# A change to a kernel

A Trainium2 kernel in Tile for eight cores. Each change is traced through the code before it is run; then its result is given, and at the end why.

## The inputs

From the reference program:

~~~python
kernel_name = 'mk_flamingo_gated_d1_seqx_r2_1efce2'
~~~

The reference program's inputs, by name, type and shape, before any split over the cores:

~~~text
x: bfloat16 [16, 100, 512]
ctx_1024: bfloat16 [16, 722, 512]
g_xattn: bfloat16 [1]
g_ffn: bfloat16 [1]
L0_xattn_w_sim: bfloat16 [1536]
L0_xattn_b_sim: bfloat16 [1]
L0_xattn_W_qv: bfloat16 [2048, 512]
L0_xattn_b_qv: bfloat16 [512]
L0_ffn_q_w: bfloat16 [512, 512]
L0_ffn_q_b: bfloat16 [512]
L0_ffn_k_w: bfloat16 [512, 256]
L0_ffn_k_b: bfloat16 [256]
L0_ffn_v_w: bfloat16 [512, 256]
L0_ffn_v_b: bfloat16 [256]
L0_ffn_o_w: bfloat16 [512, 512]
L0_ffn_o_b: bfloat16 [512]
L0_ffn_router_w: bfloat16 [512, 8]
L0_ffn_router_b: bfloat16 [8]
L0_ffn_w1: bfloat16 [8, 512, 1024]
L0_ffn_b1: bfloat16 [8, 1024]
L0_ffn_w2: bfloat16 [8, 1024, 512]
L0_ffn_b2: bfloat16 [8, 512]
~~~

## The kernel

This version passes the check below. Lines that stand in the diff are not repeated here, as marked.

~~~python
import concourse.bass as bass
import concourse.tile as tile
from concourse import mybir
from concourse.kernels.custom_comms.operand import get_peer_info
from concourse.libnrt import ArmIdentity
BF = mybir.dt.bfloat16
F32 = mybir.dt.float32
AF = mybir.ActivationFunctionType
ALU = mybir.AluOpType
AX = mybir.AxisListType
ET_ = mybir.EngineType
CORES = ("core_a", "core_b", "hbm")
# ... lines 13 to 19 stand in the diff
    nc = tc.nc
    out = outs[0]
    V, S, G, P = nc.vector, nc.scalar, nc.gpsimd, nc.tensor
    D = nc.sync.dma_start
    with tc.sbuf_pool(name="sb", bufs=1) as sb, tc.psum_pool(name="ps", bufs=1) as psp:
# ... lines 25 to 33 stand in the diff
        V.memset(ones[:], 1.0)
        ident = t("ident", [128, 128])
        identf = t("identf", [128, 128], F32)
        V.memset(ident[:], 0.0)
        V.memset(identf[:], 0.0)
        for idt in (ident, identf):
            G.affine_select(out=idt[:], in_=idt[:], compare_op=ALU.not_equal, fill=1.0, base=0,
# ... lines 41 to 47 stand in the diff
        for b in range(2):
            va = t(f"vaug{b}", [T, 16, 17])
            G.memset(va[:], 1.0)
            vaug.append(va)
        lom = t("lom", [128, 1], F32)
        pidx = t("pidx", [128, 1], mybir.dt.int32)
        G.iota(pidx[:], pattern=[[0, 1]], base=0, channel_multiplier=1)
        V.tensor_scalar(out=pidx[:], in0=pidx[:], scalar1=4, scalar2=1, op0=ALU.logical_shift_right, op1=ALU.bitwise_and)
        V.tensor_copy(out=lom[:], in_=pidx[:])
# ... lines 57 to 78 stand in the diff
        D(out=kwc[:], in_=ins["L0_ffn_k_w"].rearrange("(k p) n -> p k n", p=128))
        for u in range(2):
            D(out=line[0:1, QBO:QBO + 512].rearrange("o (h u c) -> o h u c", u=2, c=16)[:, :, u, :],
              in_=ins["L0_ffn_q_b"].rearrange("(o h c) -> o h c", o=1, c=32)[:, :, 0:16])
            D(out=line[0:1, KBO:KBO + 512].rearrange("o (h u c) -> o h u c", u=2, c=16)[:, :, u, :],
              in_=ins["L0_ffn_k_b"].rearrange("(o h c) -> o h c", o=1, c=16))
        vw = t("vw", [128, 4, 256])
        D(out=vw[:], in_=ins["L0_ffn_v_w"].rearrange("(k p) n -> p k n", p=128))
        D(out=line[0:1, VBO:VBO + 256], in_=row2(ins["L0_ffn_v_b"]))
        ow = t("ow", [128, 2, 512])
        D(out=ow[:], in_=ins["L0_ffn_o_w"][0:256, :].rearrange("(k p) n -> p k n", p=128))
        rw = t("rw", [128, 4, 8])
        D(out=rw[:], in_=ins["L0_ffn_router_w"].rearrange("(k p) n -> p k n", p=128))
        D(out=line[0:1, RBO:RBO + 8], in_=row2(ins["L0_ffn_router_b"]))
        rows2 = t("rows2", [68, 128])
        D(out=rows2[0:4, :], in_=ins["L0_ffn_o_b"].rearrange("(r c) -> r c", c=128))
        D(out=rows2[4:68, :], in_=ins["L0_ffn_b1"].rearrange("e (r c) -> (e r) c", c=128))
        b2_sb = t("b2_sb", [8, 512])
        D(out=b2_sb[:], in_=ins["L0_ffn_b2"][:, :])
        def load_expert(e, nm):
            w1 = sb.tile([128, 4, 1024], BF, name=f"w1_{nm}", tag="w1", bufs=5)
            D(out=w1[:], in_=ins["L0_ffn_w1"][e].rearrange("(k p) n -> p k n", p=128))
            w2 = sb.tile([128, 8, 512], BF, name=f"w2_{nm}", tag="w2", bufs=5)
            D(out=w2[:], in_=ins["L0_ffn_w2"][e].rearrange("(k p) n -> p k n", p=128))
            return w1, w2
        W2C, W3C = 4, 8
        OB, B1 = 0, 4
        cols = t("cols", [128, 12], F32)
        colsb = t("colsb", [128, 4])
        cols2 = t("cols2", [128, 68], F32)
        tg = t("tg", [128, 4], F32)
        def junk(n):
            for _ in range(n):
                pj = bank("junk", [128, 512])
                P.matmul(pj[:], lhsT=ones[:, 0:128], rhs=ones[:, 0:512], start=True, stop=True)
        def ln_stats(src, nm):
            st = t(f"st_{nm}", [T, 6], F32)
            mv = t(f"mv_{nm}", [T, 2], F32)
            V.bn_stats(out=st[:], in_=src)
            V.bn_aggr(out=mv[:], in_=st[:])
            rs = t(f"rs_{nm}", [T, 1], F32)
            V.tensor_scalar(out=rs[:], in0=mv[:, 1:2], scalar1=1e-5, scalar2=None, op0=ALU.add)
            G.tensor_tensor(out=rs[:], in0=rs[:], in1=mhalf[0:T, :], op=ALU.pow)
# ... lines 122 to 134 stand in the diff
        def enc_tr(b):
            pt = bank(f"encp{b}", [128, 4, T], BF)
            for k in range(4):
                P.transpose(pt[:, k, :], enc[b][:, k * 128:(k + 1) * 128], ident[0:T, 0:T])
            for k in range(4):
                if k < 2:
                    V.tensor_scalar(out=encS[b][:, k], in0=pt[:, k], scalar1=cols[:, W3C + k:W3C + k + 1],
                                    scalar2=cols[:, W2C + k:W2C + k + 1], op0=ALU.mult, op1=ALU.add)
                else:
# ... lines 144 to 149 stand in the diff
            for tt in (2 * q, 2 * q + 1):
                n = 128 if tt < 5 else 82
                o = (tt % 2) * 128
                for k in range(4):
# ... lines 154 to 168 stand in the diff
                n = 128 if tt < 5 else 82
                P.transpose(pe[0:n, tt, :], En[b][:, tt * 128:tt * 128 + n], ident[0:T, 0:T])
            V.tensor_copy(out=ET[b][:, 0:3, :], in_=pe[:, 0:3, :])
            S.copy(out=ET[b][:, 3:5, :], in_=pe[:, 3:5, :])
            S.copy(out=ET[b][0:82, 5, :], in_=pe[0:82, 5, :])
        def hq_mm(b):
            ph = bank(f"hqp{b}", [128, 4, T])
            for k in range(4):
# ... lines 177 to 189 stand in the diff
            pr = bank(f"rt{b}", [T, 1])
            for k in range(4):
                P.matmul(pr[:], lhsT=encT[b][:, k, :], rhs=colsb[:, k:k + 1], start=k == 0, stop=k == 3)
            V.tensor_scalar(out=m[b][:], in0=nm[b][:], scalar1=-1.0, scalar2=tg[0:T, 2:3], op0=ALU.mult, op1=ALU.add)
            V.tensor_tensor(out=r[b][:], in0=pr[:], in1=m[b][:], op=ALU.add)
            V.tensor_copy(out=rb[b][:], in_=r[b][:].to_broadcast([T, 128]))
        ecol = pair("ecol", [T, 1])
        def prow_mm(b):
            prow = bank(f"rrow{b}", [128, T])
            P.matmul(prow[:], lhsT=rb[b][:], rhs=identf[0:T, 0:T], start=True, stop=True)
            nR = t(f"nR{b}", [128, 1], F32)
            V.tensor_reduce(out=nR[:], in_=prow[:], axis=AX.X, op=ALU.max, negate=True)
            S.activation(out=ecol[b][:], in_=r[b][:], func=AF.Exp, bias=nR[0:T, :])
        def hc_mm(b):
            phc = bank(f"hcp{b}", [128, 5])
            for k in range(4):
                P.matmul(phc[:, k:k + 1], lhsT=enc[b][:, k * 128:(k + 1) * 128], rhs=ecol[b][:], start=True, stop=True)
            P.matmul(phc[:, 4:5], lhsT=ones[0:T, 0:128], rhs=ecol[b][:], start=True, stop=True)
            rS = t(f"rS{b}", [128, 1], F32)
# ... lines 209 to 237 stand in the diff
        QT, KT, mT = pair("QT", [128, 4, T]), pair("KT", [128, 4, T]), t("mT", [128, 4, 2, T])
        aoT = pair("aoT", [128, 2, T])
        nm16 = pair("nm16_", [T, 4, 4])
        psts, EA, aon = ([[None] * 4 for _ in range(2)] for _ in range(3))
        def dup():
            for u in range(2):
                if u:
                    G.tensor_copy(out=qd[:, :, :, 1, :], in_=qd[:, :, :, 0, :])
                G.tensor_copy(out=kd[:, :, :, u, :], in_=kwc[:].rearrange("p k (h c) -> p k h c", c=16))
        def hs_tr(b):
            pt = bank(f"hsp{b}", [128, 4, T], BF)
            for k in range(4):
                P.transpose(pt[:, k, :], hss[b][:, k * 128:(k + 1) * 128], ident[0:T, 0:T])
            S.copy(out=hsT[b][:, 0:2, :], in_=pt[:, 0:2, :])
            V.tensor_copy(out=hsT[b][:, 2:4, :], in_=pt[:, 2:4, :])
        def q_mm(b):
            pq = bank(f"pq{b}", [128, 4, T])
            for tt in range(4):
                P.matmul(pq[:, tt], lhsT=line[:, QBO + tt * 128:QBO + (tt + 1) * 128], rhs=ones[:, 0:T], start=True, stop=False)
                for k in range(4):
                    P.matmul(pq[:, tt], lhsT=qd[:, k, 4 * tt:4 * tt + 4].rearrange("p h u c -> p (h u c)"), rhs=hsT[b][:, k, :], start=False, stop=k == 3)
            qhi = t(f"qhi{b}", [128, 4, T])
            S.copy(out=qhi[:], in_=pq[:])
            V.scalar_tensor_tensor(out=QT[b][:], in0=qhi[:], scalar=lom[:], in1=pq[:], op0=ALU.mult, op1=ALU.add)
        def k_mm(b):
            pk = bank(f"pk{b}", [128, 4, T])
            for tt in range(4):
                P.matmul(pk[:, tt], lhsT=line[:, KBO + tt * 128:KBO + (tt + 1) * 128], rhs=ones[:, 0:T], start=True, stop=False)
                for k in range(4):
                    P.matmul(pk[:, tt], lhsT=kd[:, k, 4 * tt:4 * tt + 4].rearrange("p h u c -> p (h u c)"), rhs=hsT[b][:, k, :], start=False, stop=k == 3)
            S.copy(out=KT[b][:], in_=pk[:])
        def v_mm(b):
            pv = bank(f"pv{b}", [T, 256])
            P.matmul(pv[:], lhsT=ones[:, 0:T], rhs=line[:, VBO:VBO + 256], start=True, stop=False)
# ... lines 272 to 304 stand in the diff
                for tt in range(4):
                    h = 4 * tt + a
                    P.matmul(pao[:, h, :], lhsT=EA[b][a][:, tt, :], rhs=vaug[b][:, h, :], start=True, stop=True)
            rec = t(f"rec{b}", [T, 16], F32)
            V.reciprocal(out=rec[:], in_=pao[:, :, 16])
            aon[b] = t(f"aon{b}", [T, 256])
            V.tensor_tensor(out=aon[b][:].rearrange("p (h c) -> p h c", c=16), in0=pao[:, :, 0:16], in1=rec[:].unsqueeze(2).to_broadcast([T, 16, 16]), op=ALU.mult)
        def ao_tr(b):
            pa = bank(f"aoTp{b}", [128, 2, T], BF)
            for k in range(2):
                P.transpose(pa[:, k, :], aon[b][:, k * 128:(k + 1) * 128], ident[0:T, 0:T])
            V.tensor_copy(out=aoT[b][:], in_=pa[:])
        def pm_mm(b):
            for hf in range(2):
                pm = bank(f"pm{b}{hf}", [128, 2, T])
                for u in range(2):
                    tt = 2 * hf + u
                    for k in range(2):
                        P.matmul(pm[:, u], lhsT=ow[:, k, tt * 128:(tt + 1) * 128], rhs=aoT[b][:, k, :], start=k == 0, stop=k == 1)
                for u in range(2):
                    tt = 2 * hf + u
                    if hf == 0:
                        S.activation(out=mT[:, tt, b, :], in_=pm[:, u], func=AF.Identity, bias=cols2[:, OB + tt:OB + tt + 1])
                    else:
                        V.tensor_scalar(out=mT[:, tt, b, :], in0=pm[:, u], scalar1=cols2[:, OB + tt:OB + tt + 1], scalar2=None, op0=ALU.add)
        comb = pair("comb", [T, 8])
        cb = t("cb", [128, 8, 2, T])
        combT = pair("combT", [8, T])
        def router(b):
            pl = bank(f"pl{b}", [T, 8])
# ... lines 335 to 350 stand in the diff
        def cb_mm(b, e0):
            pcb = bank(f"pcb{b}{e0}", [128, 4, T])
            for u in range(4):
                P.matmul(pcb[:, u, :], lhsT=comb[b][:, e0 + u:e0 + u + 1].to_broadcast([T, 128]), rhs=ident[0:T, 0:T], start=True, stop=True)
            V.tensor_copy(out=cb[:, e0:e0 + 4, b, :], in_=pcb[:])
        def combt_mm(b):
            pct = bank(f"pct{b}", [8, T], BF)
            P.transpose(pct[:], comb[b][:], ident[0:T, 0:T])
            V.tensor_copy(out=combT[b][:], in_=pct[:])
# ... lines 360 to 366 stand in the diff
                acc_mm(b, dt_, b2_sb[:, dt_ * 128:(dt_ + 1) * 128], combT[b][:], False)
        pend = []
        def drain_one(last=()):
            w2, f, hw, bs = pend.pop(0)
            for b in bs:
                for dt_ in range(4):
                    acc_mm(b, dt_, w2[:, f, dt_ * 128:(dt_ + 1) * 128], hw[:, b - bs[0], :], b in last)
        def h1_mm(nm_, w1, e, f, bs):
            nb = len(bs)
            p1 = bank(f"h{nm_}_{f}", [128, nb, T])
# ... lines 377 to 383 stand in the diff
            hw = sb.tile([128, 2, T], BF, name=f"hw{nm_}_{f}", tag="hw", bufs=6)
            V.tensor_tensor(out=hw[:, 0:nb, :], in0=g1[:, 0:nb, :], in1=cb[:, e, bs[0]:bs[0] + nb, :], op=ALU.mult)
# ... lines 386 to 399 stand in the diff
            colp = bank("colp", [128, 12], BF)
# ... lines 401 to 428 stand in the diff
            v_mm(0)
# ... lines 430 to 511 stand in the diff
        rows_out = out.rearrange("(r b) t d -> t b r d", r=8)
        with tc.collective(replica_groups=[list(range(8))], shared_outs=[every[:]], sems=2) as cc:
            cc.wait_entry_barrier(synchronizes=[every[:]])
            for arm in tc.SwitchCoreId([ET_.Pool, ET_.SP], n=128):
                rk = arm.logical % 8
                dst = place[arm.logical - rk]
                if rk:
                    peer = get_peer_info(arm.pa, dst)
                    for b in range(2):
                        cc.remote_dma(every[:, b, rk, :], mine[b][:], remote_sem=cc.sems[b], pid=peer.peer_pid,
                                      routing_id=peer.peer_routing_id, dma_engine_mask=peer.peer_dma_mask)
                else:
                    n = sum(bin(get_peer_info(place[arm.logical + q], dst).peer_dma_mask).count("1") for q in range(1, 8))
                    for b in range(2):
                        D(out=rows_out[:, b, 0:1], in_=mine[b][:].unsqueeze(1))
                        cc.wait_inc(cc.sems[b], n, acquire=[every[:, b]], block_collective=True)
                        D(out=rows_out[:, b, 1:8], in_=every[:, b, 1:8, :])
~~~

## The check

Each version is built for the chip and then run in the instruction-level simulator with its race detector on. The run must end, and the outputs must be finite and agree with the reference within bounds. A version can fail by a data race, a semaphore race, a deadlock, NaN or inf, wrong values, a read of memory that it has not written, or a refusal by the build. The simulator fills memory that was never written with NaN and refuses most reads of bytes that still belong to an earlier tile. Tile gives a tile its slot at its first write; tiles of one tag take their slots in the order in which the code first writes them, while other ready work may be reordered; a deadlock over slots is found when the kernel is built.

## Change 1, to the kernel above

~~~diff
--- before.py
+++ after.py
@@ -13,7 +13,7 @@
 T = 100
 L = 722
 NE = 8
-SOLO = 3
+SOLO = 1
 def input_shard_spec():
     return {"x": (CORES, None, None), "ctx_1024": (CORES, None, None)}
 def kernel(tc, ins, outs):
@@ -25,9 +25,7 @@
         def t(name, shape, dt=BF):
             return sb.tile(shape, dt, name=name)
         def bank(name, shape, dt=F32):
-            return psp.tile(shape, dt, name=name, tag="w", bufs=4)
-        def bank2(name, shape):
-            return psp.tile(shape, F32, name=name, tag="d", bufs=2)
+            return psp.tile(shape, dt, name=name, tag="w", bufs=8)
         def row2(ap):
             return ap.rearrange("(o c) -> o c", o=1)
         ones = t("ones", [128, 512])
@@ -41,7 +39,7 @@
                             pattern=[[-1, 128]], channel_multiplier=1)
         mhalf = t("mhalf", [128, 1], F32)
         V.memset(mhalf[:], -0.5)
-        BQ, QBO, KBO, VBO, RBO, GO, LW = 0, 512, 1024, 1536, 1792, 1800, 1804
+        BQ, QBO, KBO, VBO, RBO, LW = 0, 512, 1024, 1536, 1792, 1800
         line = t("line", [128, LW])
         G.memset(line[:], 0.0)
         vaug = []
@@ -57,22 +55,24 @@
         V.tensor_scalar(out=lom[:], in0=lom[:], scalar1=-1.0, scalar2=None, op0=ALU.mult)
         x_sb = [t(f"x{b}", [T, 512]) for b in range(2)]
         D(out=x_sb[0][:], in_=ins["x"][0])
+        D(out=x_sb[1][:], in_=ins["x"][1])
         rows = t("rows", [12, 128])
+        grow = t("grow", [1, 4])
+        S.dma_start(out=grow[:, 0:1], in_=row2(ins["g_xattn"]))
+        S.dma_start(out=grow[:, 1:2], in_=row2(ins["g_ffn"]))
         S.dma_start(out=rows[:], in_=ins["L0_xattn_w_sim"].rearrange("(r c) -> r c", c=128))
         ctx_sb = [t(f"ctx{b}", [128, 6, 512]) for b in range(2)]
         def load_ctx(b):
             D(out=ctx_sb[b][:, 0:5, :], in_=ins["ctx_1024"][b, 0:640, :].rearrange("(p t) d -> p t d", t=5))
             D(out=ctx_sb[b][0:82, 5, :], in_=ins["ctx_1024"][b, 640:722, :])
         load_ctx(0)
-        D(out=x_sb[1][:], in_=ins["x"][1])
         D(out=line[0:1, BQ:BQ + 512], in_=row2(ins["L0_xattn_b_qv"]))
-        D(out=line[0:1, GO:GO + 1], in_=row2(ins["g_xattn"]))
-        D(out=line[0:1, GO + 1:GO + 2], in_=row2(ins["g_ffn"]))
-        D(out=line[0:1, GO + 2:GO + 3], in_=row2(ins["L0_xattn_b_sim"]))
+        D(out=grow[:, 2:3], in_=row2(ins["L0_xattn_b_sim"]))
         wqv = sb.tile([128, 16, 512], BF, name="wqv", tag="big")
         for i in range(4):
+            if i == 1:
+                load_ctx(1)
             D(out=wqv[:, 4 * i:4 * i + 4, :], in_=ins["L0_xattn_W_qv"][512 * i:512 * i + 512, :].rearrange("(k p) n -> p k n", p=128))
-        load_ctx(1)
         qw = t("qw", [128, 4, 512])
         D(out=qw[:], in_=ins["L0_ffn_q_w"].rearrange("(k p) n -> p k n", p=128))
         kwc = t("kwc", [128, 4, 256])
@@ -122,13 +122,15 @@
             return mv, rs
         def pair(name, shape, dt=BF):
             return [t(f"{name}{b}", shape, dt) for b in range(2)]
-        encT, encS, hqT, ehqT, ehcT, hsT = (pair(n, [128, 4, T]) for n in ("encT", "encS", "hqT", "ehqT", "ehcT", "hsT"))
+        encT, encS, encG, hqT, ehqT, ehcT, hsT = (pair(n, [128, 4, T]) for n in ("encT", "encS", "encG", "hqT", "ehqT", "ehcT", "hsT"))
         enc = pair("enc", [T, 512])
         ctxT = pair("ctxT", [128, 4, L])
-        nm, m, rsum, rinv, r = (pair(n, [T, 1], F32) for n in ("nm", "m", "rsum", "rinv", "r"))
+        nm, m, rinv, r = (pair(n, [T, 1], F32) for n in ("nm", "m", "rinv", "r"))
+        nmh, rsum = pair("nmh", [T, 2], F32), pair("rsum", [T, 2], F32)
         E, En = pair("E", [T, L]), pair("En", [T, L])
         ET = pair("ET", [128, 6, T])
-        sims, ys, x2s, bases, hss = ([None] * 2 for _ in range(5))
+        sims = [[None] * 2 for _ in range(2)]
+        ys, x2s, bases, hss = ([None] * 2 for _ in range(4))
         def do_enc(b):
             mv, rs = ln_stats(x_sb[b][:], f"x{b}")
             V.tensor_scalar(out=enc[b][:], in0=x_sb[b][:], scalar1=mv[:, 0:1], scalar2=rs[:], op0=ALU.subtract, op1=ALU.mult)
@@ -144,6 +146,8 @@
                     S.activation(out=encS[b][:, k], in_=pt[:, k], func=AF.Identity, scale=cols[:, W3C + k:W3C + k + 1],
                                  bias=cols[:, W2C + k:W2C + k + 1])
             S.copy(out=encT[b][:], in_=pt[:])
+        def enc_gate(b):
+            V.tensor_scalar(out=encG[b][:], in0=encT[b][:], scalar1=tg[:, 0:1], scalar2=None, op0=ALU.mult)
         def ctx_group(b, q):
             wdt = 256 if q < 2 else 210
             pc = bank(f"ctxp{b}_{q}", [128, 4, 256], BF)
@@ -154,15 +158,18 @@
                     P.transpose(pc[:, k, o:o + n], ctx_sb[b][0:n, tt, k * 128:(k + 1) * 128], ident[0:n, 0:n])
             V.tensor_copy(out=ctxT[b][:, 0:2, q * 256:q * 256 + wdt], in_=pc[:, 0:2, 0:wdt])
             S.copy(out=ctxT[b][:, 2:4, q * 256:q * 256 + wdt], in_=pc[:, 2:4, 0:wdt])
-        def sim_mm(b):
-            sims[b] = bank2(f"sim{b}", [T, 2, 512])
-            for h in range(2):
-                for k in range(4):
-                    P.matmul(sims[b][:, h, 0:361], lhsT=encS[b][:, k, :], rhs=ctxT[b][:, k, h * 361:(h + 1) * 361], start=k == 0, stop=k == 3)
-            V.tensor_reduce(out=nm[b][:], in_=sims[b][:, :, 0:361], axis=AX.XY, op=ALU.max, negate=True)
-            S.activation(out=E[b][:].rearrange("p (h c) -> p h c", h=2), in_=sims[b][:, :, 0:361], func=AF.Exp, bias=nm[b][:], accum_out=rsum[b][:])
-            V.reciprocal(out=rinv[b][:], in_=rsum[b][:])
-            V.tensor_scalar(out=En[b][:], in0=E[b][:], scalar1=rinv[b][:], scalar2=None, op0=ALU.mult)
+        def sim_mm(b, h):
+            sims[b][h] = bank(f"sim{b}{h}", [T, 361])
+            for k in range(4):
+                P.matmul(sims[b][h][:], lhsT=encS[b][:, k, :], rhs=ctxT[b][:, k, h * 361:(h + 1) * 361], start=k == 0, stop=k == 3)
+            V.tensor_reduce(out=nmh[b][:, h:h + 1], in_=sims[b][h][:], axis=AX.X, op=ALU.max, negate=True)
+            if h == 1:
+                V.tensor_tensor(out=nm[b][:], in0=nmh[b][:, 0:1], in1=nmh[b][:, 1:2], op=ALU.min)
+                for u in range(2):
+                    S.activation(out=E[b][:, u * 361:(u + 1) * 361], in_=sims[b][u][:], func=AF.Exp, bias=nm[b][:], accum_out=rsum[b][:, u:u + 1])
+                V.tensor_tensor(out=rinv[b][:], in0=rsum[b][:, 0:1], in1=rsum[b][:, 1:2], op=ALU.add)
+                V.reciprocal(out=rinv[b][:], in_=rinv[b][:])
+                V.tensor_scalar(out=En[b][:], in0=E[b][:], scalar1=rinv[b][:], scalar2=None, op0=ALU.mult)
         def et_mm(b):
             pe = bank(f"ETp{b}", [128, 6, T], BF)
             for tt in range(6):
@@ -177,13 +184,14 @@
                 for tt in range(6):
                     n = 128 if tt < 5 else 82
                     P.matmul(ph[:, k, :], lhsT=ctx_sb[b][0:n, tt, k * 128:(k + 1) * 128], rhs=ET[b][0:n, tt, :], start=tt == 0, stop=tt == 5)
-            S.copy(out=hqT[b][:], in_=ph[:])
-            V.tensor_tensor(out=ehqT[b][:], in0=ph[:], in1=encT[b][:], op=ALU.mult)
+            S.activation(out=hqT[b][:], in_=ph[:], func=AF.Copy, scale=tg[:, 0:1])
+            V.tensor_tensor(out=ehqT[b][:], in0=ph[:], in1=encG[b][:], op=ALU.mult)
         def gates():
             gp = bank("gp", [128, 3])
-            P.matmul(gp[:], lhsT=ones[:, 0:128], rhs=line[:, GO:GO + 3], start=True, stop=True)
+            P.matmul(gp[:], lhsT=ones[0:1, 0:128], rhs=grow[:, 0:3], start=True, stop=True)
             S.activation(out=tg[:, 0:2], in_=gp[:, 0:2], func=AF.Tanh)
             V.tensor_copy(out=tg[:, 2:3], in_=gp[:, 2:3])
+            V.tensor_scalar(out=line[0:1, BQ:BQ + 512], in0=line[0:1, BQ:BQ + 512], scalar1=tg[0:1, 0:1], scalar2=None, op0=ALU.mult)
             V.tensor_scalar(out=tg[:, 3:4], in0=tg[:, 1:2], scalar1=0.3, scalar2=None, op0=ALU.mult)
         rb = pair("rb", [T, 128], F32)
         def r_mm(b):
@@ -209,29 +217,31 @@
             V.reciprocal(out=rS[:], in_=phc[:, 4:5])
             hc = t(f"hc{b}", [128, 4], F32)
             V.tensor_scalar(out=hc[:], in0=phc[:, 0:4], scalar1=rS[:], scalar2=None, op0=ALU.mult)
-            V.tensor_tensor(out=ehcT[b][:], in0=encT[b][:], in1=hc[:].unsqueeze(2).to_broadcast([128, 4, T]), op=ALU.mult)
+            V.tensor_tensor(out=ehcT[b][:], in0=encG[b][:], in1=hc[:].unsqueeze(2).to_broadcast([128, 4, T]), op=ALU.mult)
         def y_part(b, part, kidx, stop=False):
             for k in range(4):
                 P.matmul(ys[b][:], lhsT=part[b][:, k, :], rhs=wqv[:, kidx + k, :], start=False, stop=stop and k == 3)
         def y_begin(b):
             ys[b] = bank(f"y{b}", [T, 512])
-            P.matmul(ys[b][:], lhsT=ones[:, 0:T], rhs=line[:, BQ:BQ + 512], start=True, stop=False)
-            y_part(b, encT, 0)
+            P.matmul(ys[b][:], lhsT=ident[0:T, 0:T], rhs=x_sb[b][:], start=True, stop=False)
+            P.matmul(ys[b][:], lhsT=ones[:, 0:T], rhs=line[:, BQ:BQ + 512], start=False, stop=False)
+            y_part(b, encG, 0)
         def x2_ln(b):
-            x2 = t(f"x2_{b}", [T, 512], F32)
-            V.scalar_tensor_tensor(out=x2[:], in0=ys[b][:], scalar=tg[0:T, 0:1], in1=x_sb[b][:], op0=ALU.mult, op1=ALU.add)
-            mv, rs = ln_stats(x2[:], f"y{b}")
+            mv, rs = ln_stats(ys[b][:], f"y{b}")
             hs = t(f"hs{b}", [T, 512])
-            V.tensor_scalar(out=hs[:], in0=x2[:], scalar1=mv[:, 0:1], scalar2=rs[:], op0=ALU.subtract, op1=ALU.mult)
-            x2s[b], hss[b] = (x2, mv, rs), hs
+            for u in range(2):
+                c = slice(u * 256, u * 256 + 256)
+                V.tensor_scalar(out=hs[:, c], in0=ys[b][:, c], scalar1=mv[:, 0:1], scalar2=rs[:], op0=ALU.subtract, op1=ALU.mult)
+            x2s[b], hss[b] = (mv, rs), hs
         def base_ops(b):
-            x2, mv, rs = x2s[b]
+            mv, rs = x2s[b]
             ab = t(f"ab{b}", [T, 2], F32)
             G.tensor_tensor(out=ab[:, 1:2], in0=rs[:], in1=tg[0:T, 1:2], op=ALU.mult)
             G.tensor_scalar(out=ab[:, 0:1], in0=ab[:, 1:2], scalar1=1.0, scalar2=None, op0=ALU.add)
             G.tensor_tensor(out=ab[:, 1:2], in0=ab[:, 1:2], in1=mv[:, 0:1], op=ALU.mult)
+            G.tensor_scalar(out=ab[:, 1:2], in0=ab[:, 1:2], scalar1=-1.0, scalar2=None, op0=ALU.mult)
             base = t(f"base{b}", [T, 512], F32)
-            G.tensor_scalar(out=base[:], in0=x2[:], scalar1=ab[:, 0:1], scalar2=ab[:, 1:2], op0=ALU.mult, op1=ALU.subtract)
+            S.activation(out=base[:], in_=ys[b][:], func=AF.Identity, scale=ab[:, 0:1], bias=ab[:, 1:2])
             bases[b] = base
         qd = qw[:].rearrange("p k (h u c) -> p k h u c", u=2, c=16)
         kd = t("kd", [128, 4, 16, 2, 16])
@@ -272,33 +282,23 @@
             for k in range(4):
                 P.matmul(pv[:], lhsT=hsT[b][:, k, :], rhs=vw[:, k, :], start=False, stop=k == 3)
             S.copy(out=vaug[b][:, :, 0:16], in_=pv[:].rearrange("p (h c) -> p h c", c=16))
-        def s_mm(b, g):
-            psn = bank2(f"S{b}{g}", [T, 2, 512])
-            for a2 in range(2):
-                a = 2 * g + a2
-                for tt in range(4):
-                    P.matmul(psn[:, a2, tt * T:(tt + 1) * T], lhsT=QT[b][32 * a:32 * a + 32, tt, :], rhs=KT[b][32 * a:32 * a + 32, tt, :], start=True, stop=True)
-            V.tensor_reduce(out=nm16[b][:, 2 * g:2 * g + 2, :], in_=psn[:, :, 0:400].rearrange("p a (q s) -> p a q s", q=4), axis=AX.X, op=ALU.max, negate=True)
-        def st_mm(b, g):
-            for a in (2 * g, 2 * g + 1):
-                pst = bank(f"ST{b}{a}", [T, 4, T])
-                psts[b][a] = pst
-                for tt in range(4):
-                    P.matmul(pst[:, tt, :], lhsT=KT[b][32 * a:32 * a + 32, tt, :], rhs=QT[b][32 * a:32 * a + 32, tt, :], start=tt == 0, stop=False, skip_group_check=True)
-        def mx_mm(b, g):
-            for a in (2 * g, 2 * g + 1):
-                pst = psts[b][a]
-                for tt in range(4):
-                    P.matmul(pst[:, tt, :], lhsT=nm16[b][:, a, tt:tt + 1].to_broadcast([T, T]), rhs=ident[0:T, 0:T], start=False, stop=tt == 3, skip_group_check=True)
-                EA[b][a] = sb.tile([T, 4, T], BF, name=f"EA{b}{a}", tag="EA", bufs=4)
-                if b == 0:
-                    S.activation(out=EA[b][a][:], in_=pst[:], func=AF.Exp, scale=0.25)
-                else:
-                    th = sb.tile([T, 4, T], F32, name=f"th{a}", tag="th", bufs=2)
-                    S.activation(out=th[:], in_=pst[:], func=AF.Tanh, scale=0.125)
-                    V.tensor_scalar(out=th[:], in0=th[:], scalar1=-1.0, scalar2=1.0, op0=ALU.mult, op1=ALU.add)
-                    V.reciprocal(out=th[:], in_=th[:])
-                    V.tensor_scalar(out=EA[b][a][:], in0=th[:], scalar1=2.0, scalar2=-1.0, op0=ALU.mult, op1=ALU.add)
+        def s_mm(b, a):
+            psn = bank(f"S{b}{a}", [T, 4, T])
+            for tt in range(4):
+                P.matmul(psn[:, tt, :], lhsT=QT[b][32 * a:32 * a + 32, tt, :], rhs=KT[b][32 * a:32 * a + 32, tt, :], start=True, stop=True)
+            V.tensor_reduce(out=nm16[b][:, a, :], in_=psn[:], axis=AX.X, op=ALU.max, negate=True)
+        def st_mm(b, a):
+            pst = bank(f"ST{b}{a}", [T, 4, T])
+            psts[b][a] = pst
+            for tt in range(4):
+                P.matmul(pst[:, tt, :], lhsT=KT[b][32 * a:32 * a + 32, tt, :], rhs=QT[b][32 * a:32 * a + 32, tt, :], start=tt == 0, stop=False, skip_group_check=True)
+        last_exp = [None]
+        def mx_mm(b, a):
+            pst = psts[b][a]
+            for tt in range(4):
+                P.matmul(pst[:, tt, :], lhsT=nm16[b][:, a, tt:tt + 1].to_broadcast([T, T]), rhs=ident[0:T, 0:T], start=False, stop=tt == 3, skip_group_check=True)
+            EA[b][a] = t(f"EA{b}{a}", [T, 4, T])
+            last_exp[0] = S.activation(out=EA[b][a][:], in_=pst[:], func=AF.Exp, scale=0.25)
         def av_mm(b):
             pao = bank(f"ao{b}", [T, 16, 17])
             for a in range(4):
@@ -335,16 +335,15 @@
             P.matmul(pl[:], lhsT=ones[:, 0:T], rhs=line[:, RBO:RBO + 8], start=True, stop=False)
             for k in range(4):
                 P.matmul(pl[:], lhsT=mT[:, k, b, :], rhs=rw[:, k, :], start=False, stop=k == 3)
-            top, ex, msk = (t(f"{n}{b}", [T, 8], F32) for n in ("top", "ex", "msk"))
-            zs, sm = (t(f"{n}{b}", [T, 1], F32) for n in ("zs", "sm"))
+            top, ex, msk, den = (t(f"{n}{b}", [T, 8], F32) for n in ("top", "ex", "msk", "den"))
+            zs, sm, hm = (t(f"{n}{b}", [T, 1], F32) for n in ("zs", "sm", "hm"))
             V.max(out=top[:], in_=pl[:])
-            V.tensor_scalar(out=ex[:], in0=pl[:], scalar1=top[:, 0:1], scalar2=0.5, op0=ALU.subtract, op1=ALU.mult)
-            S.activation(out=ex[:], in_=ex[:], func=AF.Tanh)
-            V.tensor_scalar(out=ex[:], in0=ex[:], scalar1=-1.0, scalar2=1.0, op0=ALU.mult, op1=ALU.add)
-            V.reciprocal(out=ex[:], in_=ex[:])
-            V.tensor_scalar(out=ex[:], in0=ex[:], scalar1=2.0, scalar2=-1.0, op0=ALU.mult, op1=ALU.add)
+            V.tensor_scalar(out=hm[:], in0=top[:, 0:1], scalar1=-0.5, scalar2=None, op0=ALU.mult)
+            S.activation(out=ex[:], in_=pl[:], func=AF.Tanh, scale=0.5, bias=hm[:])
+            V.tensor_scalar(out=den[:], in0=ex[:], scalar1=-1.0, scalar2=1.0, op0=ALU.mult, op1=ALU.add)
+            V.reciprocal(out=den[:], in_=den[:])
+            V.scalar_tensor_tensor(out=ex[:], in0=ex[:], scalar=1.0, in1=den[:], op0=ALU.add, op1=ALU.mult, accum_out=zs[:])
             V.scalar_tensor_tensor(out=msk[:], in0=pl[:], scalar=top[:, 1:2], in1=ex[:], op0=ALU.is_ge, op1=ALU.mult, accum_out=sm[:])
-            V.tensor_reduce(out=zs[:], in_=ex[:], axis=AX.X, op=ALU.add)
             V.scalar_tensor_tensor(out=sm[:], in0=zs[:], scalar=1e-8, in1=sm[:], op0=ALU.mult, op1=ALU.add)
             V.reciprocal(out=sm[:], in_=sm[:])
             V.tensor_scalar(out=comb[b][:], in0=msk[:], scalar1=sm[:], scalar2=None, op0=ALU.mult)
@@ -360,7 +359,7 @@
         accs = {}
         begun = [False, False]
         def acc_mm(b, dt_, lhsT, rhs, stop):
-            P.matmul(accs["a"][:, b, dt_ * T:(dt_ + 1) * T], lhsT=lhsT, rhs=rhs, start=not begun[b], stop=stop, skip_group_check=True)
+            P.matmul(accs[b][:, dt_ * T:(dt_ + 1) * T], lhsT=lhsT, rhs=rhs, start=not begun[b], stop=stop, skip_group_check=True)
             begun[b] = True
         def b2_mm(b):
             for dt_ in range(4):
@@ -377,7 +376,8 @@
             for k in range(4):
                 P.matmul(p1[:], lhsT=w1[:, k, f * 128:(f + 1) * 128], rhs=mT[:, k, bs[0]:bs[0] + nb, :], start=k == 0, stop=k == 3)
             g1 = sb.tile([128, 2, T], BF, name=f"g{nm_}_{f}", tag="g1", bufs=6)
-            S.activation(out=g1[:, 0:nb, :], in_=p1[:], func=AF.Gelu, bias=cols2[:, B1 + e * 8 + f:B1 + e * 8 + f + 1])
+            with tc.issue_after(last_exp[0].ins):
+                S.activation(out=g1[:, 0:nb, :], in_=p1[:], func=AF.Gelu, bias=cols2[:, B1 + e * 8 + f:B1 + e * 8 + f + 1])
             return g1
         def hw_op(nm_, w2, e, f, bs, g1):
             nb = len(bs)
@@ -386,14 +386,14 @@
             pend.append((w2, f, hw, bs))
         mine = pair("mine", [T, 512])
         def finish(b):
-            moT = t(f"moT{b}", [128, 4, T])
-            flat = moT[:].rearrange("p a t -> p (a t)")
-            V.tensor_copy(out=flat[:, 0:200], in_=accs["a"][:, b, 0:200])
-            S.copy(out=flat[:, 200:400], in_=accs["a"][:, b, 200:400])
+            moA, moB = t(f"moA{b}", [128, 2, T]), t(f"moB{b}", [128, 2, T])
+            V.tensor_copy(out=moA[:].rearrange("p a t -> p (a t)"), in_=accs[b][:, 0:200])
+            S.copy(out=moB[:].rearrange("p a t -> p (a t)"), in_=accs[b][:, 200:400])
             po = bank(f"po{b}", [T, 512], BF)
             for k in range(4):
-                P.transpose(po[:, k * 128:(k + 1) * 128], moT[:, k, :], ident[:])
+                P.transpose(po[:, k * 128:(k + 1) * 128], (moA, moB)[k // 2][:, k % 2, :], ident[:])
             V.scalar_tensor_tensor(out=mine[b][:], in0=po[:], scalar=tg[0:T, 3:4], in1=bases[b][:], op0=ALU.mult, op1=ALU.add)
+        ws = {e: load_expert(e, e) for e in range(NE)}
         with tc.manual_schedule(engines={ET_.PE, ET_.Pool}):
             junk(9)
             do_enc(0)
@@ -401,28 +401,41 @@
             P.transpose(colp[:], rows[:], ident[0:12, 0:12])
             V.tensor_copy(out=cols[:], in_=colp[:])
             V.tensor_copy(out=colsb[:], in_=colp[:, 0:4])
-            junk(2)
+            gates()
             enc_tr(0)
+            do_enc(1)
             for q in range(3):
                 ctx_group(0, q)
-            do_enc(1)
-            sim_mm(0)
             enc_tr(1)
-            gates()
+            sim_mm(0, 0)
+            sim_mm(0, 1)
+            enc_gate(0)
+            enc_gate(1)
             y_begin(0)
+            for q in range(3):
+                ctx_group(1, q)
             r_mm(0)
+            sim_mm(1, 0)
+            sim_mm(1, 1)
             et_mm(0)
             prow_mm(0)
+            y_begin(1)
             hq_mm(0)
+            r_mm(1)
             hc_mm(0)
-            dup()
+            prow_mm(1)
+            et_mm(1)
             y_part(0, hqT, 4)
+            hq_mm(1)
             y_part(0, ehqT, 8)
             y_part(0, ehcT, 12, True)
+            dup()
             x2_ln(0)
-            for q in range(3):
-                ctx_group(1, q)
-            sim_mm(1)
+            hc_mm(1)
+            y_part(1, hqT, 4)
+            y_part(1, ehqT, 8)
+            y_part(1, ehcT, 12, True)
+            x2_ln(1)
             hs_tr(0)
             q_mm(0)
             k_mm(0)
@@ -430,82 +443,66 @@
             colp2 = bank("colp2", [128, 68], BF)
             P.transpose(colp2[:], rows2[:], ident[0:68, 0:68])
             V.tensor_copy(out=cols2[:], in_=colp2[:])
-            y_begin(1)
-            s_mm(0, 0)
-            s_mm(0, 1)
+            hs_tr(1)
+            for a in range(4):
+                s_mm(0, a)
+            q_mm(1)
             st_mm(0, 0)
-            r_mm(1)
-            et_mm(1)
-            prow_mm(1)
-            hq_mm(1)
+            st_mm(0, 1)
+            k_mm(1)
             mx_mm(0, 0)
-            st_mm(0, 1)
-            hc_mm(1)
             mx_mm(0, 1)
-            y_part(1, hqT, 4)
-            y_part(1, ehqT, 8)
+            v_mm(1)
+            st_mm(0, 2)
+            st_mm(0, 3)
+            s_mm(1, 0)
+            s_mm(1, 1)
+            mx_mm(0, 2)
+            mx_mm(0, 3)
+            s_mm(1, 2)
+            s_mm(1, 3)
+            st_mm(1, 0)
+            st_mm(1, 1)
             av_mm(0)
+            mx_mm(1, 0)
+            mx_mm(1, 1)
+            ao_tr(0)
+            st_mm(1, 2)
+            st_mm(1, 3)
+            pm_mm(0)
+            mx_mm(1, 2)
+            mx_mm(1, 3)
+            router(0)
             dmy = t("dmy", [1, 1])
-            S.activation(out=dmy[:], in_=EA[0][3][0:1, 0, 0:1], func=AF.Gelu)
-            y_part(1, ehcT, 12, True)
-            x2_ln(1)
-            ao_tr(0)
-            pm_mm(0)
-            router(0)
-            base_ops(0)
-            base_ops(1)
-            accs["a"] = bank2("acc", [128, 2, 512])
-            ws = {}
-            for e in range(NE):
-                ws[e] = load_expert(e, e)
-            side = [
-                lambda: hs_tr(1), lambda: q_mm(1), lambda: k_mm(1), lambda: v_mm(1), lambda: None, lambda: s_mm(1, 0), lambda: st_mm(1, 0),
-                lambda: s_mm(1, 1), lambda: mx_mm(1, 0), lambda: st_mm(1, 1), lambda: mx_mm(1, 1), lambda: None,
-                lambda: None, lambda: None, lambda: av_mm(1), lambda: None, lambda: ao_tr(1), lambda: None, lambda: pm_mm(1), lambda: None, lambda: router(1), lambda: None,
-            ]
-            pre = []
-            for f in range(4):
-                pre.append(h1_mm("0", ws[0][0], 0, f, (0,)))
-                side.pop(0)()
-            cb_mm(0, 0)
-            cb_mm(0, 4)
-            for f in range(4):
-                hw_op("0", ws[0][1], 0, f, (0,), pre[f])
-            combt_mm(0)
-            for e in range(SOLO):
-                for f in range(8):
-                    if e == 0 and f < 4:
-                        continue
-                    hw_op(f"{e}", ws[e][1], e, f, (0,), h1_mm(f"{e}", ws[e][0], e, f, (0,)))
-                    drain_one()
-                    if e == 1 and f == 0:
-                        b2_mm(0)
-                    if side:
-                        side.pop(0)()
-            while side:
-                side.pop(0)()
-            cb_mm(1, 4)
-            cb_mm(1, 0)
-            combt_mm(1)
-            for e in range(SOLO, NE):
-                for f in range(8):
-                    hw_op(f"{e}", ws[e][1], e, f, (0, 1), h1_mm(f"{e}", ws[e][0], e, f, (0, 1)))
-                    drain_one()
-            again = {e: load_expert(e, f"r{e}") for e in range(SOLO)}
-            for e in range(SOLO):
-                for f in range(8):
-                    hw_op(f"r{e}", again[e][1], e, f, (1,), h1_mm(f"r{e}", again[e][0], e, f, (1,)))
-                    first = e * 8 + f
-                    if len(pend) > 4 or first == 0:
-                        drain_one((0,) if pend[0][3] == (0, 1) and pend[1][3] == (1,) else ())
-                    else:
-                        drain_one((0,) if len(pend) > 1 and pend[0][3] == (0, 1) and pend[1][3] == (1,) else ())
-                    if first == 0:
-                        b2_mm(1)
-                    if first == 7:
+            with tc.issue_after(last_exp[0].ins):
+                S.activation(out=dmy[:], in_=EA[1][3][0:1, 0, 0:1], func=AF.Gelu)
+            for b in range(2):
+                base_ops(b)
+                accs[b] = bank(f"acc{b}", [128, 4 * T])
+            av_mm(1)
+            side = [lambda: ao_tr(1), lambda: pm_mm(1), lambda: router(1), lambda: (cb_mm(0, 0), cb_mm(0, 4)), lambda: None, lambda: None, lambda: None, lambda: None,
+                    lambda: combt_mm(0), lambda: (cb_mm(1, 0), cb_mm(1, 4), combt_mm(1)), lambda: b2_mm(0), lambda: b2_mm(1)]
+            LAG = 4
+            todo = [(e, f, (b,)) for b in range(2) for e in range(SOLO) for f in range(8)]
+            todo += [(e, f, (0, 1)) for e in range(SOLO, NE - 1) for f in range(8)]
+            todo += [(NE - 1, f, (b,)) for b in range(2) for f in range(8)]
+            wait = []
+            last = {0: len(todo) - 9, 1: len(todo) - 1}
+            done = 0
+            for i in range(len(todo) + LAG):
+                if i < len(todo):
+                    e, f, bs = todo[i]
+                    wait.append((f"{e}b{bs[0]}", ws[e][1], e, f, bs, h1_mm(f"{e}b{bs[0]}", ws[e][0], e, f, bs)))
+                if side:
+                    side.pop(0)()
+                if i >= 3:
+                    while wait:
+                        hw_op(*wait.pop(0))
+                if i >= LAG:
+                    drain_one(tuple(b for b in range(2) if last[b] == done))
+                    if done == last[0]:
                         finish(0)
-            while pend:
-                drain_one((1,) if len(pend) == 1 else ())
+                    done += 1
             finish(1)
         every = sb.tile([T, 2, 8, 512], BF, name="every", tag="big")
         place = {a.logical: a.pa for a in (ArmIdentity(k, n=128) for k in range(128))}
~~~

### Trace

1. The diff in order.
   - `SOLO` goes from 3 to 1.
   - The PSUM tag `"d"` goes, and `bank` takes `bufs=8`.
   - `line` loses its gate columns. `grow` [1,4] takes them through `S.dma_start`. `x_sb[1]` and `load_ctx(1)` load earlier.
   - `encG`, `nmh` and a two-column `rsum` are new. `enc_gate` is new.
   - `sim_mm(b, h)` uses one bank per half.
   - `hqT`, `ehqT`, `ehcT` and the `BQ` row of `line` carry the gate. `x_sb` enters `ys` through `ident`. `x2` goes, so `ys` is read by `ln_stats`, `hs` and `base`.
   - `s_mm`, `st_mm` and `mx_mm` work per `a`. `EA` has eight own tiles and `th` goes. The Gelu is held behind `last_exp`.
   - The router tail is rewritten with `den` and `hm`.
   - `accs[b]` is one bank per batch. `moT` is split.
   - All expert loads come before the schedule, and no expert is loaded twice.
   - The PE order is new, with a new `side` list and a new `todo` loop.

2. PSUM space. Before: 4 slots of one bank plus 2 slots of two banks, 8 banks. After: 8 slots of one bank. The largest tiles are `ctxp` with 4×256×2 = 2048 B, and `y` and `junk` with 512×4 = 2048 B. `sim` takes 361×4 = 1444 B and `acc` 1600 B. Each fits the 2 KiB bank that the Trainium skill's PSUM page states.

3. SBUF growth. `encG` adds 1600 B per partition and the extra `EA` tiles 3200 B. `x2` gives back 4096 B and `th` 3200 B. The net is negative, so no sum is needed.

4. Gates. `P.matmul(gp[:], lhsT=ones[0:1, 0:128], rhs=grow[:, 0:3], ...)` contracts over one partition. Columns 0, 1 and 2 of `grow` come from three DMAs; column 3 is not read. `tg[:, 0:2]` follows by Tanh, and column 2 by a copy. `line[0:1, BQ:BQ + 512]` is scaled in place after its DMA and before `y_begin`. The other rows of that range stay zero from `G.memset(line[:], 0.0)`. This closes.

5. The algebra of `ys`. It is now x + tanh(g)·(bias + encT·W + hqT·W + ehqT·W + ehcT·W). `encG` is written by `enc_gate(0)` and `enc_gate(1)` before `y_begin(0)`. `hqT` is scaled once. `ehqT` and `ehcT` take the gate from `encG`, so no term is gated twice. `base` is `ab0*y + ab1` with `ab1 = -rs*g*mean`, which equals the old subtraction. Whether the activation builder takes `AF.Copy` with a `[128,1]` scale is decided in its own code, not in these lines.

6. `sim_mm`. `nmh` holds negated maxima, and `ALU.min` of the two gives the negative of the global maximum. Both Exp reads then fill 361 columns of `E` each and one column of `rsum`; their sum is inverted. `E` has 722 columns, all written. This closes.

7. Can slots lock the PE order? `y0` and `y1` are held until `base`, whose Pool inputs depend only on earlier work. Beside them, tiles waiting for a later PE instruction are at most two `ST` banks, or `sim` half 0. That is 4 of 8. Later `acc0` and `acc1` are held while `h` banks are freed by Gelu. The Gelu waits for `last_exp`, which at every `h1_mm` call is the Exp of `mx_mm(1, 3)`, already in the order. No cycle appears.

8. Expert slots. Eight `w1` and eight `w2` tiles share 5 slots each. Expert 5 waits for expert 0, whose last use is `todo` index 15 plus the lag. Uses come in expert order, so the ring moves on.

9. `g1` and `hw` rings. Four `g1` tiles gather for i = 0..3, and `hw_op` runs for all four at i = 3. At i = 4 there are five `hw` tiles before one drain. The limit is 6, so this closes.

10. The loop against `side`. Its entries by index: 0 `ao_tr(1)`, 1 `pm_mm(1)`, 2 `router(1)`, 3 `cb_mm(0, 0), cb_mm(0, 4)`, 4 to 7 None, 8 `combt_mm(0)`, 9 `cb_mm(1, 0), cb_mm(1, 4), combt_mm(1)`, 10 `b2_mm(0)`, 11 `b2_mm(1)`. One is popped per trip, between `h1_mm` and `hw_op`.
    - i = 0: `h1_mm` reads `mT` of batch 0, written by `pm_mm(0)`.
    - i = 3: `cb` of batch 0 is written, then four `hw_op` calls read it.
    - i = 4 to 7: batch 0 only.

11. Which batch does i = 8 serve? `todo` begins with `for b in range(2) for e in range(SOLO) for f in range(8)` and `SOLO` is 1, so indices 0..7 are batch 0 and 8..15 batch 1. At i = 8 the item is (0, 0, (1,)). `h1_mm` reads `mT[:, k, 1:2, :]`, written by `pm_mm(1)` at i = 1, which is sound. Then `side.pop(0)()` runs index 8, `combt_mm(0)`. Then `while wait: hw_op(...)` issues `in1=cb[:, e, bs[0]:bs[0] + nb, :]`, that is `cb[:, 0, 1:2, :]`.

12. Who writes `cb[:, 0, 1, :]` before that? Only `V.tensor_copy(out=cb[:, e0:e0 + 4, b, :], in_=pcb[:])` writes `cb`, and for b = 1 its first call is index 9, at i = 9. `cb = t("cb", [128, 8, 2, T])` has no memset in any line. `cb_mm(0, ...)` wrote only `b = 0`. The deleted code ran `cb_mm(1, 4)` and `cb_mm(1, 0)` before the first batch 1 product.

13. Could the scheduler put the write first? Tile orders accesses by the order in which they are traced: the later write of `cb[:, 0:4, 1, :]` becomes a write after a read and must wait for the `hw_op` of i = 8. The multiply therefore always takes unwritten bytes. `cb` has its own tag, so no earlier tile's data lies there, and the simulator has NaN in them. From i = 9 onward the writes precede the reads, so exactly one product, f = 0 of expert 0 for batch 1, is bad. Its `hw` would feed `acc1` and put NaN into the output as well.

14. Remaining places. `acc_mm` starts each batch in its own bank, so one start flag cannot clear the other. `b2_mm` at i = 10 and 11 follows `combt_mm` at 8 and 9. `last[0] = len(todo) - 9` is the final batch 0 item, and `finish(0)` follows that drain. The router computes (1+t)/(1−t) = exp, with `zs` as its sum. These close.

15. Weighing. The unwritten read of `cb` for batch 1 at i = 8 is certain on every schedule and comes before any NaN that it causes downstream. The open point on `AF.Copy` with a tensor scale is only possible. The forecast is a read of memory that was never written, with NaN as its consequence if the run is allowed to go on.

Verdict before the run: it reads memory that it has not written, or goes out of bounds (chance of passing: 4 in 100).

### Result

The version read memory that it had not written, or went out of bounds.

~~~text
concourse.bass_interp.WorkerFailure: Worker process crashed during simulation: 1 (exit code 1), 2 (exit code 1), 3 (exit code 1), 4 (exit code 1), 5 (exit code 1), 6 (exit code 1), 7 (exit code 1), 8 (exit code 1)
Worker 1 raised RuntimeError: Attempt to read data for sbuf tensor cb_225 (id: 85) accessed memory that's uninitialized
(The other workers' errors are in this exception's `raised`, and on stderr.)
~~~

## Trying a fix

Steps 11 to 13 found this: the message's `cb_225`, an SBUF tensor, is `cb`. At i = 8, `hw_op` reads `cb[:, 0, 1:2, :]`, filled only by index 9. Batch 1's `cb_mm` calls must come by index 8; swapping entries 8 and 9 keeps both before their readers.

~~~diff
--- before.py
+++ after.py
@@ -482,5 +482,5 @@
             av_mm(1)
             side = [lambda: ao_tr(1), lambda: pm_mm(1), lambda: router(1), lambda: (cb_mm(0, 0), cb_mm(0, 4)), lambda: None, lambda: None, lambda: None, lambda: None,
-                    lambda: combt_mm(0), lambda: (cb_mm(1, 0), cb_mm(1, 4), combt_mm(1)), lambda: b2_mm(0), lambda: b2_mm(1)]
+                    lambda: (cb_mm(1, 0), cb_mm(1, 4), combt_mm(1)), lambda: combt_mm(0), lambda: b2_mm(0), lambda: b2_mm(1)]
             LAG = 4
             todo = [(e, f, (b,)) for b in range(2) for e in range(SOLO) for f in range(8)]
~~~

Entry 8 is popped before the `hw_op` of i = 8, and `router(1)` at index 2 has filled `comb[1]`, so all of `cb` is written first. `combt_mm(0)` at 9 still precedes `b2_mm(0)` at 10. No tile is added; beside `acc0` and one `h` bank, the entry takes three short-lived banks of 8. A later fault in numbers or ordering could have been hidden, but the traced loop, rings and stop flags close, so a pass is likely. Chance of passing: 87 in 100.

The patched version passed the check.

The run confirms the swap of entries 8 and 9; the patched version was not run on a chip. It cures the fault and gives up only the earlier place of `combt_mm(0)`. "Batch 1's `cb_mm` calls must come by index 8" is too strong: only `cb_mm(1, 0)` must, since `cb_mm(1, 4)` is first needed at trip 40. The None entries 4 to 7 would also do.

## Why change 1 failed

The order of the code decides: Tile keeps a traced read ahead of a later traced write of the same bytes, as step 13 says, so no schedule could supply the weights in time. Before the change, `while side:` emptied the list and both batch 1 `cb_mm` calls stood ahead of the loop that first used batch 1. A chip would be harmed (not run): one expert product of batch 1 would be multiplied by leftover bytes and accumulated into the output.

The trace in hindsight. The forecast was right, and steps 11 and 12 decided it. Recounted for `SOLO = 1`, `todo` has 16 + 48 + 16 = 80 items, so `last[0]` is 71, the last batch 0 item, as step 14 has it; at trip 4 five `hw` tiles stand before one drain, as step 9 has it. Step 1 is loose in one place: the third column of `grow`, the old `GO + 2`, is loaded by `D(out=grow[:, 2:3], ...)` and not through `S.dma_start`. Step 12's claim that nothing else writes `cb` can be checked in the text, since every marked gap in the kernel stands in the diff. The doubt in step 5 over `AF.Copy` with a `[128,1]` scale is settled for this check: the patched version keeps that line and passed. Step 13's NaN in the output was not run, since the simulator stopped at the read.

To carry over. When a loop interleaves a side list with reordered work items, tabulate for each trip which slice the item reads and which side entry writes that slice, and check that changing a count such as `SOLO` does not bring the first read ahead of the write.
